# A change to a kernel

A Trainium2 kernel in raw Bass. Each change is traced through the code before it is run; then its result is given, and at the end why.

## The inputs

From the reference program:

~~~python
kernel_name = 'mk_sandwich_d1_jaxref_r8_631e5f'
~~~

The reference program's inputs, by name, type and shape:

~~~text
L0_attn_x: float32 [4, 512, 256]
L0_attn_Wq1: float32 [256, 128]
L0_attn_Wq2: float32 [128, 512]
L0_attn_Wk1: float32 [256, 128]
L0_attn_Wk2: float32 [128, 512]
L0_attn_Wv: float32 [256, 512]
L0_attn_Wo: float32 [512, 256]
L0_attn_norm_w: float32 [512]
L0_ffn_W1: float32 [6, 1024, 256]
L0_ffn_B1: float32 [6, 1024]
L0_ffn_W2: float32 [6, 256, 1024]
L0_ffn_B2: float32 [6, 256]
L0_ffn_LN_G: float32 [5, 256]
L0_ffn_LN_B: float32 [5, 256]
~~~

## The kernel

This version passes the check below. Parts that the changes do not touch are left out, as marked.

~~~python
import numpy as np
import concourse.bass as bass
from concourse import mybir
from contextlib import ExitStack
NT = 4
NB = 6
SPIN = 15
TAIL = 2
TOK = 512
TAIL = 2
LAG = 3
RING = 4
EARLY = 2
XR = 4
HR = 4
SR = 2
EPS_LN = 1e-5
EPS_RMS = 1e-6
A_AT = [0.0, 20.4, 55.5, 91.9]
A_LONG = [22.0, 31.5, 43.7, 43.1]
F_AT = 50.01
W_AT = 10.46
F_MIX = 5.97
F_STEP = 2.62
LASTS = {"sync": 0.45, "scalar": 0.62, "vector": 0.68, "gpsimd": 1.3, "tensor": 1.52,
         "_st": 0.41, "_mv": 0.16, "_nm": 0.6, "_rs": 1.05, "_ve": 0.22, "_ng": 0.22, "_nb": 0.22, "ms": 0.16,
         "turn": 0.6, "turned": 0.6, "zk": 0.84, "zq": 0.84, "rms": 0.6, "proj": 1.6, "ua": 1.07, "u": 0.62,
         "t1": 0.6, "t2": 0.72, "a": 0.73, "scan": 1.28, "olo": 0.8, "o": 0.68, "ssum": 1.36,
         "f_rs": 0.75, "f_nm": 0.41, "x1": 0.8, "ghi": 0.7, "gf": 0.66,
         "wp_hi": 1.06, "wv_hi": 1.06, "wo_hi": 1.06, "wq1_hi": 0.42, "wk1_hi": 0.42,
         "wp_lo": 1.45, "wq2_lo": 1.45, "wk2_lo": 1.45, "wv_lo": 2.4, "wo_lo": 2.4, "wq1_lo": 0.42, "wk1_lo": 0.8,
         "wo_scaled": 1.9, "wo_sum": 1.15, "wo_mean": 0.16, "bias": 0.23, "nw": 0.22,
         "sum1": 1.45, "sum2": 1.45, "mu": 0.27, "va": 0.27, "vae": 0.16, "rsd": 2.92, "nn": 0.74, "y": 0.74,
         "ft": 0.38, "inj": 1.9, "end": 1.6, "fin0": 0.41, "fin1": 0.75,
         "mhalf": 0.1, "quarter": 0.1, "half": 0.1, "one": 0.06, "warm": 2.9, "idle_in": 0.53, "spin": 5.7}
FREE = {"sync": 0.0, "scalar": 0.11, "vector": 0.09, "gpsimd": 0.05, "tensor": 0.16}
HOP = 0.07
LAND = 2.1
RATE = 2.4e5
def arrange(queues, ring_free, slot_free, moved):
    todo = {e: sorted(q, key=lambda o: (o[0], o[1])) for e, q in queues.items()}
    order = {e: [] for e in queues}
    clock = {e: 0.0 for e in queues}
    ends, issued = {}, set()
    banks, bank_of, prior = [None] * (RING + EARLY), {}, {}
    shut = set()
    slots, slot_of = [None] * XR, {}
    wire = 0.0
    def kept(who):
        if who[0] != "mm1":
            return shut
        last = who[1] == 4 * NB - 1
        return shut | set(range(RING - 2 if last else RING, RING + EARLY))
    def lasts(e, done):
        if done is None:
            return LASTS[e] if e != "gpsimd" else 0.69
        return LASTS.get(done[0], LASTS.get(done[0][-3:], LASTS[e]))
    def free(places, freed_by, but=()):
        found = None
        for i, who in enumerate(places):
            if i in but:
# ... lines 62 to 119 left out
        done = o[4]
# ... lines 121 to 150 left out
def f_key(g):
    return F_AT + F_MIX * min(g, 16) + F_STEP * max(g - 16, 0)
def sandwich(nc, x, wq1, wk1, wq2, wk2, wv, wo, nw, w1, b1, w2, b2, lng, lnb, ident_in, out):
    f32 = mybir.dt.float32
    f32r = mybir.dt.float32r
    ALU = mybir.AluOpType
    ACT = mybir.ActivationFunctionType
    ctx = ExitStack()
    with ctx:
        def sb(name, shape, dt=f32):
            return ctx.enter_context(nc.sbuf_tensor(name, shape, dt))
        X = sb("X", [128, NT, 4, 256])
        R = sb("R", [128, NT, 4, 256])
        XH = sb("XH", [128, XR, 2, TOK], f32r)
        XL = sb("XL", [128, XR, 2, TOK], f32r)
        WH = sb("WH", [128, 2, 4096], f32r)
        WL = sb("WL", [128, 2, 4096], f32r)
        STG = sb("STG", [128, SR, 1024])
        HH = sb("HH", [128, HR, TOK], f32r)
        HL = sb("HL", [128, HR, TOK], f32r)
        BS = sb("BS", [128, NB * 2])
        LG = sb("LG", [128, NB * 2 - 2])
        LB = sb("LB", [128, NB * 2 - 2])
        SA = sb("SA", [128, TOK])
        TB = sb("TB", [128, TOK])
        MB = sb("MB", [128, 2, TOK])
# ... lines 177 to 180 left out
        MU = sb("MU", [128, 16])
        VS = sb("VS", [128, 16])
        VN = sb("VN", [128, 16])
        RN = sb("RN", [128, 16])
        FB = sb("FB", [128, TOK])
        AB = sb("AB", [128, 2, TOK])
        KB = sb("KB", [128, 2, TOK])
        QB = sb("QB", [128, 4, TOK])
        SB = sb("SB", [128, 4, TOK])
        UH = sb("UH", [128, 2, TOK], f32r)
        UL = sb("UL", [128, 2, TOK], f32r)
        OH = sb("OH", [128, 2, TOK], f32r)
        OL = sb("OL", [128, 2, TOK], f32r)
        B1 = sb("B1", [128, NB * 8])
        NW = sb("NW", [128, 4])
        ID = sb("ID", [128, 128])
        ONE = sb("ONE", [128, 1])
        WARM = sb("WARM", [128, 1])
        QU = sb("QU", [128, 1])
        MH = sb("MH", [128, 16])
        ST = sb("ST", [128, NT, 4, 6])
        MV = sb("MV", [128, NT, 4, 2])
        VE = sb("VE", [128, NT, 4])
        RS = sb("RS", [128, NT, 4])
        MS = sb("MS", [128, NT, 4])
        NM = sb("NM", [128, NT, 4])
        NBS = sb("NBS", [128, NT, 4])
        HALF = sb("HALF", [128, 1])
        BK = [ctx.enter_context(nc.psum_tensor(f"BK{i}", [128, TOK], f32)) for i in range(8)]
        PA = [BK[6], BK[7]]
        ACC = [[BK[4], BK[5]], [BK[6], BK[7]]]
        SUMS = nc.dram_tensor("sums", (4 * NB, 2, 128, 16), f32, kind="Internal").ap()
        queues = {e: [] for e in ("sync", "scalar", "vector", "gpsimd", "tensor")}
        sems, place = {}, {}
        ring_free, slot_free = {}, {}
        bank_of, slot_of, moved = {}, {}, {}
        def op(engine, key, waits, emit, done=None, step=1):
            queues[engine].append((key, len(queues[engine]), waits, emit, done, step))
        def product(key, waits, emit, done, freed):
            ring_free[done] = freed
            op("tensor", key, [*waits, ("ring", done)], lambda e: emit(e, bank_of[done]), done)
        def load(key, dst, src, name, waits=(), engine="sync"):
            moved[name] = 4 * int(np.prod(dst.shape))
            op(engine, key, waits, lambda e: e.dma_start(dst, src), name, 16)
        AW = {"q1": 0, "k1": 256, "q2": 512, "k2": 1024, "v": 1536, "o": 2560}
        raw = {"q1": R[:, 3, 0, :], "k1": R[:, 3, 1, :],
               "q2": R[:, 3, 2:4, :].rearrange("p a n -> p (a n)"),
               "k2": R[:, 2, 0:2, :].rearrange("p a n -> p (a n)"),
               "v": R[:, 1, :, :].rearrange("p a n -> p (a n)"),
               "o": STG[:, 0, :]}
        size = {"q1": 256, "k1": 256, "q2": 512, "k2": 512, "v": 1024, "o": 1024}
        srcs = {"q1": wq1, "k1": wk1, "q2": wq2, "k2": wk2, "v": wv, "o": wo}
        for c in range(4):
            load(-100 + c, X[:, 0, c, :], x[0][:, c, :], (f"ldx0{c}",),
                 engine="sync" if c % 2 == 0 else "scalar")
        for w, key in (("q1", -97), ("k1", -96), ("q2", -93), ("k2", -92), ("v", -91)):
            load(key, raw[w], srcs[w], ("ldw_" + w,))
        load(-95, ID[:, :], ident_in, ("ldid",))
        for t in range(1, NT):
            load(-80 + t, X[:, t, :, :], x[t], (f"ldx{t}",))
        load(-85, NW[:, :], nw, ("ldnw",))
        load(-84, raw["o"], srcs["o"], ("ldw_o",))
        load(-70, B1[:, :], b1, ("ldb1",))
        load(-69, BS[:, :], b2, ("ldb2",))
        load(-68, LG[:, :], lng, ("ldlg",))
        load(-67, LB[:, :], lnb, ("ldlb",))
        op("vector", -100, [], lambda e: e.memset(ONE[:, :], 1.0), ("one",))
        op("gpsimd", -100, [], lambda e: e.memset(MH[:, :], -0.5), ("mhalf",))
        op("gpsimd", -99, [], lambda e: e.memset(QU[:, :], 0.25), ("quarter",))
        op("gpsimd", -98.9, [], lambda e: e.memset(HALF[:, :], 0.5), ("half",))
        op("gpsimd", -4, [("ldnw",)], lambda e: e.tensor_scalar(NW[:, :], NW[:, :], -1.0, 1.0, ALU.mult, ALU.mult), ("nw",))
        op("gpsimd", -98, [], lambda e: e.memset(OH[:, 0, :].bitcast(f32), 1.0), ("idle_in",))
        def spin(e):
            for i in range(SPIN):
                r = e.matmul(PA[1][:, :], OH[:, 0, 0:128], OH[:, 0, :], start=True, stop=True)
            return r
        op("tensor", -100, [("idle_in",)], spin, ("spin",))
        op("scalar", -96.5, [("one",)], lambda e: e.activation(WARM[:, :], ONE[:, :], ACT.Gelu), ("warm",))
        def split(key, src, hi, lo, name, ready, hi_waits=(), lo_waits=(), lo_engine="gpsimd"):
            op("scalar", key, [*ready, *hi_waits],
               lambda e: e.activation(hi, src, ACT.Copy), (name + "_hi",))
            op(lo_engine, key + 0.5, [(name + "_hi",), *ready, *lo_waits],
               lambda e: e.tensor_tensor(lo, src, hi.bitcast(f32), ALU.subtract), (name + "_lo",))
        for w, key in (("q1", -60), ("k1", -59), ("q2", -12.6), ("k2", -12.4), ("v", -12.2)):
            a, early = AW[w], w in ("q1", "k1")
            split(key, raw[w], WH[:, 1, a:a + size[w]], WL[:, 1, a:a + size[w]], "w" + w, [("ldw_" + w,)],
                  hi_waits=[("after", ("xhi", "l1", 0, 1))] if w == "v" else [],
                  lo_waits=[("f_nm", c) for c in range(4)], lo_engine="vector" if early else "gpsimd")
        op("gpsimd", -2, [("ldw_o",), ("nw",)],
           lambda e: e.tensor_tensor(STG[:, 0, :].rearrange("p (m n) -> p m n", m=4),
                                     STG[:, 0, :].rearrange("p (m n) -> p m n", m=4),
                                     NW[:, :].unsqueeze(2).to_broadcast([128, 4, 256]), ALU.mult),
           ("wo_scaled",))
        split(0.5, raw["o"], WH[:, 1, 2560:3584], WL[:, 1, 2560:3584], "wo", [("wo_scaled",)])
        def piece(p):
            b, i = (p - 1) // 4, (p - 1) % 4
            src = (w1 if i < 2 else w2)[b][:, (i % 2) * 1024:(i % 2) * 1024 + 1024]
            return b, i, src, 1024 * i
        for p in range(1, 1 + 4 * NB):
# ... lines 280 to 282 left out
            else:
                key = f_key(32 * (b - 1)) + 12.0 + 14.0 * i
                if b == 1:
                    key = A_AT[3] + A_LONG[3] + 8.0 + 12.0 * i
            slot = p % SR
            freed = []
            if p >= SR:
                prev = p - SR
                freed = [("wo_lo",)] if prev == 0 else [("wp_lo", prev, 0), ("wp_lo", prev, 1)]
            load(key - 12 if b else -60 + i, STG[:, slot, :], src, (f"ldp{slot}", p), freed)
            if b == 0:
# ... lines 294 to 308 left out
           lambda e: e.tensor_tensor(BS[:, 2:], BS[:, 2:], LB[:, :], ALU.add), ("bias",))
        def feat(t, k):
            return R[:, t, :, k * 128:(k + 1) * 128]
        def by_chunk(ap):
            return ap.rearrange("p (c m) -> p c m", c=4)
        def stats(key, name, t, src, ready, gap=0.0):
            for c in range(4):
                op("vector", key + gap * c, [w for w in ready(c)],
                   lambda e, c=c: e.bn_stats(ST[:, t, c, :], src(c)), (name + "_st", t, c))
            for c in range(4):
                op("vector", key + gap * 4 + 0.01 * c, [(name + "_st", t, c)],
                   lambda e, c=c: e.bn_aggr(MV[:, t, c, :], ST[:, t, c, :]), (name + "_mv", t, c))
            every = [(name + "_mv", t, c) for c in range(4)]
            if name == "l2":
                op("gpsimd", key + gap * 4 + 0.5, [*every, ("ms", t)],
                   lambda e: e.tensor_tensor(VE[:, t, :], MV[:, t, :, 1], MS[:, t, :], ALU.add), (name + "_ve", t))
            else:
                op("gpsimd", key + gap * 4 + 0.5, every,
                   lambda e: e.tensor_scalar(VE[:, t, :], MV[:, t, :, 1], EPS_LN, 1.0, ALU.add, ALU.mult),
                   (name + "_ve", t))
            op("gpsimd", key + gap * 4 + 0.55, every,
               lambda e: e.tensor_scalar(NM[:, t, :], MV[:, t, :, 0], -1.0, 1.0, ALU.mult, ALU.mult), (name + "_ng", t))
            op("gpsimd", key + gap * 4 + 0.6, [(name + "_ve", t), ("mhalf",)],
               lambda e: e.tensor_tensor(RS[:, t, :], VE[:, t, :], MH[:, 0:4], ALU.pow),
               (name + "_rs", t))
            op("gpsimd", key + gap * 4 + 0.7, [(name + "_rs", t), (name + "_ng", t)],
               lambda e: e.tensor_tensor(NBS[:, t, :], NM[:, t, :], RS[:, t, :], ALU.mult), (name + "_nb", t))
        def norm(key, name, t, dst, src, gap=0.0, extra=()):
            for c in range(4):
                op("scalar", key + gap * c, [(name + "_nb", t), (name + "_rs", t), *extra],
                   lambda e, c=c: e.activation(dst[:, c, :], src(c), ACT.Identity, bias=NBS[:, t, c:c + 1],
                                               scale=RS[:, t, c:c + 1]),
                   (name + "_nm", t, c))
        def first_norm(K, src, ready):
            for c in range(4):
                op("vector", K + 0.4 * c, ready(c), lambda e, c=c: e.bn_stats(ST[:, 0, c, :], src(c)), ("f_st", c))
                op("vector", K + 0.4 * c + 0.2, [("f_st", c)],
                   lambda e, c=c: e.bn_aggr(MV[:, 0, c, :], ST[:, 0, c, :]), ("f_mv", c))
            for h in range(2):
                two = slice(2 * h, 2 * h + 2)
                op("gpsimd", K + 1 + h, [("f_mv", 2 * h), ("f_mv", 2 * h + 1)],
                   lambda e, two=two: e.tensor_scalar(VE[:, 0, two], MV[:, 0, two, 1], EPS_LN, 1.0, ALU.add, ALU.mult),
                   ("f_ve", h))
                op("gpsimd", K + 1.2 + h, [("f_ve", h), ("mhalf",)],
                   lambda e, two=two: e.tensor_tensor(RS[:, 0, two], VE[:, 0, two], MH[:, 0:2], ALU.pow), ("f_rs", h))
            for c in range(4):
                op("vector", K + 2 + c, [("f_rs", c // 2), ("f_mv", c)],
                   lambda e, c=c: e.tensor_scalar(R[:, 0, c, :], src(c), MV[:, 0, c, 0:1], RS[:, 0, c:c + 1],
                                                  ALU.subtract, ALU.mult), ("f_nm", c))
            slot_free["l1", 0] = ("v", 0, 3)
            for k in range(2):
                def tr(e, bank, cs, k=k):
                    for c in cs:
                        m = e.transpose(bank[:, c * 128:(c + 1) * 128], R[:, 0, c, k * 128:(k + 1) * 128], ID[:, :])
                    return m
                ev = ("turn", "l1", 0, k)
                product(K + 4 + 0.1 * k, [("f_nm", 0), ("f_nm", 1), ("ldid",)],
                        lambda e, bank, tr=tr: tr(e, bank, (0, 1)), ev, ("xlo", "l1", 0, k))
                op("tensor", K + 6 + 0.1 * k, [("f_nm", 2), ("f_nm", 3), ("after", ev)],
                   lambda e, tr=tr, ev=ev: tr(e, bank_of[ev], (2, 3)), ("turned", k))
                op("scalar", K + 6.5 + 0.1 * k, [("turned", k), ("slot", "l1", 0)],
                   lambda e, k=k, ev=ev: e.activation(XH[:, slot_of["l1", 0], k, :], bank_of[ev][:, :], ACT.Copy),
                   ("xhi", "l1", 0, k))
                op("vector", K + 7 + 0.1 * k, [("xhi", "l1", 0, k), ("slot", "l1", 0)],
                   lambda e, k=k, ev=ev: e.tensor_tensor(XL[:, slot_of["l1", 0], k, :], bank_of[ev][:, :],
                                                         XH[:, slot_of["l1", 0], k, :].bitcast(f32), ALU.subtract),
                   ("xlo", "l1", 0, k))
        def turn(key, name, t, ready, last_use, gap=1.2):
            slot_free[name, t] = last_use
            for k in range(2):
                def tr(e, bank, k=k):
                    for c in range(4):
                        m = e.transpose(bank[:, c * 128:(c + 1) * 128], R[:, t, c, k * 128:(k + 1) * 128], ID[:, :])
                    return m
                ev = ("turn", name, t, k)
                product(key + gap * k, [*ready, ("ldid",)], tr, ev, ("xlo", name, t, k))
                op("scalar", key + gap * k + 0.8, [ev, ("slot", name, t)],
                   lambda e, k=k, ev=ev: e.activation(XH[:, slot_of[name, t], k, :], bank_of[ev][:, :], ACT.Copy),
                   ("xhi", name, t, k))
                if name == "l3":
                    op("scalar", key + gap * k + 1.3, [ev, ("after", ("xhi", name, t, k))],
                       lambda e, k=k, ev=ev: e.activation(feat(t, k), by_chunk(bank_of[ev][:, :]), ACT.Copy),
                       ("xn", t, k))
                op("vector", key + gap * k + 1.5,
                   [("xhi", name, t, k), ("slot", name, t)] + ([("xn", t, k)] if name == "l3" else []),
                   lambda e, k=k, ev=ev: e.tensor_tensor(XL[:, slot_of[name, t], k, :], bank_of[ev][:, :],
                                                         XH[:, slot_of[name, t], k, :].bitcast(f32), ALU.subtract),
                   ("xlo", name, t, k))
        def xt(name, t, k):
            return XH[:, slot_of[name, t], k, :], XL[:, slot_of[name, t], k, :]
        def mm3(e, dst, pairs, first=True, last=True, fresh=None):
            todo = []
            for (sh, sl), (mh, ml) in pairs:
                todo += [(sl, mh), (sh, ml), (sh, mh)]
            for i, (s, m) in enumerate(todo):
                r = e.matmul(dst, s, m, start=first and i == 0, stop=last and i == len(todo) - 1)
            return r
        def w_att(name, a, n):
            a += AW[name]
            return WH[:, 1, a:a + n], WL[:, 1, a:a + n]
        for t in range(NT):
            A, LONG = A_AT[t], A_LONG[t]
            def x_of(c, t=t):
                return X[:, t, c, :]
            def p_of(c):
                return PA[c // 2][:, (c % 2) * 256:(c % 2) * 256 + 256]
            x_in = (lambda c: [(f"ldx0{c}",)]) if t == 0 else (lambda c, t=t: [(f"ldx{t}",)])
# ... lines 416 to 418 left out
            else:
                stats(A - 16, "l1", t, x_of, x_in, 0.5)
                norm(A - 11, "l1", t, R[:, t], x_of, 0.5, raw_done)
                turn(A - 7.5, "l1", t, [("l1_nm", t, c) for c in range(4)], ("v", t, 3))
            for q in range(2):
                w = ("q1", "k1")[q]
                ev = ("u", t, q)
                half = ("ua", t, q)
                def up_hi(e, bank, w=w, t=t):
                    for k in range(2):
                        (wh, wl), (xh, xl) = w_att(w, 128 * k, 128), xt("l1", t, k)
                        e.matmul(bank[:, :], wl, xh, start=(k == 0), stop=False)
                        r = e.matmul(bank[:, :], wh, xh, start=False, stop=False)
                    return r
                def up_lo(e, w=w, t=t, half=half):
                    for k in range(2):
                        (wh, wl), (xh, xl) = w_att(w, 128 * k, 128), xt("l1", t, k)
                        r = e.matmul(bank_of[half][:, :], wh, xl, start=False, stop=(k == 1))
                    return r
                product(A - 3 + q, [("xhi", "l1", t, k) for k in range(2)] + [(f"w{w}_lo",)], up_hi, half, ("ulo", t, q))
                op("tensor", A - 2.9 + q, [("xlo", "l1", t, k) for k in range(2)] + [("after", half)], up_lo, ev)
                ufree = [] if t < 1 else [("zq" if q == 0 else "zk", t - 1, 3)]
                op("scalar", A - 2 + q, [ev, *ufree],
                   lambda e, q=q, half=half: e.activation(UH[:, q, :], bank_of[half][:, :], ACT.Copy), ("uhi", t, q))
                op("vector", A - 1.4 + q, [("uhi", t, q), *ufree],
                   lambda e, q=q, half=half: e.tensor_tensor(UL[:, q, :], bank_of[half][:, :],
                                                             UH[:, q, :].bitcast(f32), ALU.subtract), ("ulo", t, q))
            for m in range(4):
                ev = ("zq", t, m)
                product(A + 0.8 * m, [("ulo", t, 0), ("wq2_lo",)] + ([("after", ("v", t - 1, 3))] if t else []),
                        lambda e, bank, m=m: mm3(e, bank[:, :], [(w_att("q2", 128 * m, 128), (UH[:, 0, :], UL[:, 0, :]))]),
                        ev, ("q", t, m))
                used = [(n, t - 1, m) for n in ("osq", "ohi", "olo")] if t else []
                op("scalar", A + 0.9 + 0.8 * m, [ev, *used],
                   lambda e, m=m, ev=ev: e.activation(QB[:, m, :], bank_of[ev][:, :], ACT.Tanh, scale=0.5), ("tq", t, m))
                op("vector", A + 1.6 + 0.8 * m, [("tq", t, m), ev],
                   lambda e, m=m, ev=ev: e.scalar_tensor_tensor(QB[:, m, :], QB[:, m, :], 1.0, bank_of[ev][:, :],
                                                                ALU.add, ALU.mult), ("q", t, m))
            for m in range(4):
                M = A + 2.0 + (LONG - 2) / 4 * m
                i = 4 * t + m
                p = i % 2
                def before(name, d=2, i=i):
                    return [(name, (i - d) // 4, (i - d) % 4)] if i >= d else []
                zk, v = ("zk", t, m), ("v", t, m)
# ... lines 464 to 492 left out
                def proj(e, p=p, m=m):
                    wh, wl = w_att("o", 256 * m, 256)
                    for c in range(4):
                        oh, ol = (h[:, p, c * 128:(c + 1) * 128] for h in (OH, OL))
                        dst = PA[c // 2][:, (c % 2) * 256:(c % 2) * 256 + 256]
                        for i, (s, w) in enumerate(((ol, wh), (oh, wl), (oh, wh))):
                            r = e.matmul(dst, s, w, start=(m == 0 and c % 2 == 0 and i == 0),
                                         stop=(m == 3 and i == 2), skip_group_check=True)
                    return r
                op("tensor", M + 8.8, [("olo", t, m), ("ohi", t, m), ("wo_lo",)]
                   + ([("after", ("proj", t, m - 1))] if m else [("l2_nm", t - 1, c) for c in range(4)] if t else []), proj, ("proj", t, m))
            for m in range(1, 4):
                op("gpsimd", A + 2.0 + (LONG - 2) / 4 * m + 8.6,
                   [("osq", t, m), ("osq", t, 0) if m == 1 else ("ssum", t, m - 1)],
                   lambda e, m=m: e.tensor_tensor(SB[:, 0, :], SB[:, 0, :], SB[:, m, :], ALU.add), ("ssum", t, m))
            def rms(e, bank):
                for c in range(4):
                    r = e.matmul(bank[:, c:c + 1], SB[:, 0, c * 128:(c + 1) * 128], ONE[:, :],
                                 start=(c == 0), stop=True, skip_group_check=True)
                return r
            Z = M + 9.5
            product(Z, [("ssum", t, 3), ("one",)], rms, ("rms", t), ("ms", t))
            op("vector", Z + 0.3, [("rms", t)],
               lambda e, t=t: e.tensor_scalar(MS[:, t, :], bank_of["rms", t][:, 0:4], EPS_LN / 512, 16 * EPS_RMS * EPS_LN,
                                              ALU.mult, ALU.add), ("ms", t))
            stats(Z + 1, "l2", t, p_of, lambda c, t=t: [("proj", t, m) for m in range(4)], 0.4)
            norm(Z + 4.5, "l2", t, R[:, t], p_of, 0.3, [("turned", k) if t == 0 else ("turn", "l1", t, k) for k in range(2)])
            for c in range(4):
                op("gpsimd", Z + 5.5 + 0.6 * c, [("l2_nm", t, c)],
                   lambda e, t=t, c=c: e.tensor_tensor(X[:, t, c, :], X[:, t, c, :], R[:, t, c, :], ALU.add),
                   ("x1", t, c))
            stats(Z + 7, "l3", t, x_of, lambda c, t=t: [("x1", t, c)], 0.4)
            norm(Z + 11.5, "l3", t, R[:, t], x_of, 0.3, [("x1", t, c) for c in range(4)])
            turn(Z + 13, "l3", t, [("l3_nm", t, c) for c in range(4)], ("mm1", t, 7))
        def gather(key, n, s, part, whole, ready, free):
            put, got = (f"put{s + 1}", n), (f"got{s + 1}", n)
            load(key, SUMS[n, s], part, put, [ready])
            src = SUMS[n, s].rearrange("(g q) b -> q g b", g=4)
            for h in range(4):
                load(key + 2.5 + 0.1 * h, whole[32 * h:32 * h + 32], src, got if h == 3 else (f"{got[0]}{'abc'[h]}", n),
                     [put, *free])
        def layer_norm(E, n, b, t):
            p, name = n % 2, f"f{b}"
            def before(*names):
                return [(x[:-1], n - 1, 1) if x in ("nn1", "ctr1") else (x, n - 1) for x in names if n]
            op("gpsimd", E + 1.5, [("y", n, 0), ("y", n, 1), *before("tr2")],
               lambda e: e.tensor_tensor(by_chunk(SA[:, :]), feat(t, 0), feat(t, 1), ALU.add), ("sum1", n))
            op("vector", E + 3.2, [("sum1", n), *before("red2")], lambda e: e.transpose(TB[:, :], SA[:, :]), ("tr1", n))
            op("vector", E + 3.9, [("tr1", n)],
               lambda e: e.tensor_reduce(P1[:, p, :], TB[:, :].rearrange("p (b f) -> p b f", f=32),
                                         mybir.AxisListType.X, ALU.add), ("red1", n))
            gather(E + 4.8, n, 0, P1[:, p, :], G1[:, p], ("red1", n), before("tot1"))
            op("vector", E + 9.8, [("got1", n), *before("mub")],
# ... lines 546 to 574 left out
            for k in range(2):
                g, s = LG[:, 2 * b + k:2 * b + k + 1], LB[:, 2 * b + k:2 * b + k + 1]
                op("vector", E + 26.2 + 0.7 * k, [("rsb", n), ("ldlg",), ("sqr", n, k)],
                   lambda e, k=k, g=g: e.scalar_tensor_tensor(feat(t, k), feat(t, k), g, by_chunk(MB[:, 1, :]),
                                                              ALU.mult, ALU.mult), ("nn", n, k))
                op("scalar", E + 27 + 0.7 * k, [("nn", n, k), ("ldlb",), ("slot" if k else "give", name, t)],
                   lambda e, k=k, s=s: e.activation(by_chunk(XH[:, slot_of[name, t], k, :]), feat(t, k),
                                                    ACT.Identity, bias=s), ("xhi", name, t, k))
                op("vector", E + 27.8 + 0.7 * k, [("xhi", name, t, k)],
                   lambda e, k=k, s=s: e.scalar_tensor_tensor(
                       by_chunk(XL[:, slot_of[name, t], k, :]), feat(t, k), s,
                       by_chunk(XH[:, slot_of[name, t], k, :].bitcast(f32)), ALU.add, ALU.subtract),
                   ("xlo", name, t, k))
        END = [ACC[0][0], ACC[0][1], BK[RING - 2], BK[RING - 1]]
        ends = []
        def inject(K, n, t, b):
            for k in range(2):
                op("scalar", K - 12 + 0.7 * k, [("xlo", f"f{b - 1}", t, k), ("bias",), ("ldb2",)],
                   lambda e, k=k: e.activation(feat(t, k), feat(t, k), ACT.Identity,
                                               bias=BS[:, 2 * b + k:2 * b + k + 1]), ("res", k))
            def put(e):
                for c in range(4):
                    for k in range(2):
                        r = e.matmul(END[c][:, 128 * k:128 * k + 128], feat(t, k)[:, c, :], ID[:, :],
                                     start=(k == 0), stop=False, skip_group_check=True)
                return r
            op("tensor", K, [("res", 0), ("res", 1), *(("z_nm", n - 2, c) for c in range(4)),
                             ("claim", RING - 2), ("claim", RING - 1)], put, ("inj", n))
        def last_tile(E, n, t, b):
            done = [(x, n, j) for j in range(8 - TAIL, 8) for x in ("hlo", "ghi")]
            done += [("wp_lo", 3 + 4 * b + i, h) for i in range(2) for h in range(2)]
            for c in range(4):
                def both(e, c=c):
                    for f in ends[8 - TAIL:]:
                        r = f(e, chunks=(c,))
                    return r
                K = E + 1.4 * c
                op("tensor", E - 2 + 0.5 * c, [*done, ("after", ("mm2", n, 7 - TAIL) if c == 0 else ("end", c - 1))],
                   both, ("end", c))
                half = AB[:, c // 2, 256 * (c % 2):256 * (c % 2) + 256]
                op("vector", K + 0.4, [("end", c)], lambda e, c=c: e.bn_stats(ST[:, t, c, :], END[c][:, 0:256]), ("z_st", n, c))
                op("vector", K + 0.5, [("z_st", n, c)], lambda e, c=c: e.bn_aggr(MV[:, t, c, :], ST[:, t, c, :]), ("z_mv", n, c))
                op("gpsimd", K + 0.8, [("z_mv", n, c)],
                   lambda e, c=c: e.tensor_scalar(VE[:, t, c:c + 1], MV[:, t, c, 1:2], EPS_LN, 1.0, ALU.add, ALU.mult),
                   ("z_ve", n, c))
                op("gpsimd", K + 0.9, [("z_ve", n, c), ("mhalf",)],
                   lambda e, c=c: e.tensor_tensor(RS[:, t, c:c + 1], VE[:, t, c:c + 1], MH[:, 0:1], ALU.pow),
                   ("z_rs", n, c))
                op("scalar", K + 0.8, [("z_mv", n, c)],
                   lambda e, c=c: e.activation(MS[:, t, c:c + 1], MV[:, t, c, 0:1], ACT.Copy, scale=-1.0), ("z_ng", c))
                op("scalar", K + 0.9, [("z_ng", c), ("end", c)],
                   lambda e, c=c, half=half: e.activation(half, END[c][:, 0:256], ACT.Identity, bias=MS[:, t, c:c + 1]),
                   ("z_ct", c))
                op("vector", K + 2.0, [("z_ct", c), ("z_rs", n, c), ("inj", n)],
                   lambda e, c=c, half=half: e.scalar_tensor_tensor(R[:, t, c, :], half, RS[:, t, c:c + 1], X[:, t, c, :],
                                                                    ALU.mult, ALU.add), ("fin0", t, c))
                load(K + 3, out[t][:, c, :], R[:, t, c, :], ("stored", t, c), [("fin0", t, c)])
        for n in range(4 * NB):
            b, t = n // 4, n % 4
            src = "l3" if b == 0 else f"f{b - 1}"
            acc = 0 if n < 2 else (n + 1) % 2
            for j in range(8):
                g = 8 * n + j
                K = f_key(g)
                def at(name, d, g=g):
                    return [(name, (g - d) // 8, (g - d) % 8)] if g >= d else []
                ev = ("mm1", n, j)
                if j == 0:
                    steps2 = []
                def mm1(e, bank, b=b, t=t, j=j, src=src):
                    return mm3(e, bank[:, :], [((WH[:, b % 2, 1024 * k + 128 * j:1024 * k + 128 * j + 128],
                                                 WL[:, b % 2, 1024 * k + 128 * j:1024 * k + 128 * j + 128]),
                                                xt(src, t, k)) for k in range(2)])
                product(K, [("xlo", src, t, 1), *(("wp_lo", 1 + 4 * b + i, h) for i in range(2) for h in range(2))], mm1, ev, ("hlo", n, j))
                hs = g % HR
                bias = B1[:, 8 * b + j:8 * b + j + 1]
                op("scalar", K + 1.5, [("mm1", n, j), *at("mm2", HR), ("ldb1",)],
                   lambda e, ev=ev, hs=hs, bias=bias: e.activation(HH[:, hs, :], bank_of[ev][:, :], ACT.Gelu, bias=bias),
                   ("ghi", n, j))
                op("scalar", K + 2.2, [("mm1", n, j), ("after", ("ghi", n, j))],
                   lambda e, ev=ev, bias=bias: e.activation(bank_of[ev][:, :], bank_of[ev][:, :], ACT.Gelu, bias=bias),
                   ("gf", n, j))
                op("vector", K + 2.9, [("gf", n, j), ("ghi", n, j), *at("mm2", HR)],
                   lambda e, ev=ev, hs=hs: e.tensor_tensor(HL[:, hs, :], bank_of[ev][:, :], HH[:, hs, :].bitcast(f32),
                                                           ALU.subtract), ("hlo", n, j))
                def mm2(e, b=b, j=j, hs=hs, acc=acc):
                    for k in range(2):
                        a = 2048 + 256 * j + 128 * k
                        wh, wl = WH[:, b % 2, a:a + 128], WL[:, b % 2, a:a + 128]
                        for i, (w, h) in enumerate(((wl, HH), (wh, HH), (wh, HL))):
                            r = e.matmul(ACC[acc][k][:, :], w, h[:, hs, :], start=(j == 0 and i == 0),
                                         stop=(j == 7 and i == 2))
                    return r
                def by_token(e, chunks=range(4), b=b, j=j, hs=hs):
                    a = 2048 + 256 * j
                    wh, wl = WH[:, b % 2, a:a + 256], WL[:, b % 2, a:a + 256]
                    for c in chunks:
                        hh, hl = (h[:, hs, c * 128:(c + 1) * 128] for h in (HH, HL))
                        for i, (h, w) in enumerate(((hh, wl), (hh, wh), (hl, wh))):
                            r = e.matmul(END[c][:, 0:256], h, w, start=False, stop=(j == 7 and i == 2),
                                         skip_group_check=True)
                    return r
# ... lines 677 to 692 left out
            E = f_key(8 * n + 7 + LAG) + 3.0
# ... lines 694 to 704 left out
            def token(c, acc=acc):
                return ACC[acc][c // 2][:, (c % 2) * 256:(c % 2) * 256 + 256]
            for c in range(4):
                def tr(e, t=t, c=c, token=token):
                    for k in range(2):
                        m = e.transpose(token(c)[:, 128 * k:128 * k + 128], feat(t, k)[:, c, :], ID[:, :])
                    return m
                K = E + 2 + 1.3 * c
# ... lines 713 to 735 left out
        bank_of.update((d, BK[i]) for d, i in banks.items())
        slot_of.update(slots)
        owner = {}
        for e, q in order.items():
            for key, _, waits, emit, done, step in q:
# ... lines 741 to 743 left out
                if s not in sems:
                    sems[s] = [ctx.enter_context(nc.semaphore("s_" + s)), 0]
# ... lines 746 to 749 left out
        def resolve(w):
            return prior[w] if w[0] in ("ring", "slot", "claim", "give") else None if w[0] == "after" else w
        def issue(eng, name):
            seen = {}
            for key, _, waits, emit, done, step in order[name]:
                for w in waits:
                    w = resolve(w)
# ... lines 757 to 763 left out
                if done is not None:
                    last.then_inc(sems[done[0]][0], step)
        block = ctx.enter_context(nc.Block())
        @block.sync
        def _(eng):
            issue(eng, "sync")
        @block.scalar
        def _(eng):
            issue(eng, "scalar")
        @block.vector
        def _(eng):
            issue(eng, "vector")
        @block.gpsimd
        def _(eng):
            issue(eng, "gpsimd")
        @block.tensor
        def _(eng):
            issue(eng, "tensor")
def kernel(**inputs):
# ... lines 783 to 804 left out
    for name, v in feat.items():
        v = np.ascontiguousarray(v)
        arrays[f"in_{name}"] = v
        args.append(nc.dram_tensor(f"in_{name}", v.shape, mybir.dt.from_np(v.dtype), kind="ExternalInput").ap())
    out = nc.dram_tensor("out_0", (4, 128, 4, 256), mybir.dt.float32, kind="ExternalOutput").ap()
# ... lines 810 to 814 left out
~~~

## The check

Each version is built for the chip and then run in the instruction-level simulator with its race detector on. The run must end, and the outputs must be finite and agree with the reference within bounds. A version can fail by a data race, a semaphore race, a deadlock, NaN or inf, wrong values, a read of memory that it has not written, or a refusal by the build. The simulator fills memory that was never written with NaN and refuses most reads of bytes that still belong to an earlier tile.

## Change 1, to the kernel above

~~~diff
--- before.py
+++ after.py
@@ -4,10 +4,9 @@
 from contextlib import ExitStack
 NT = 4
 NB = 6
-SPIN = 15
-TAIL = 2
+SPIN = 13
+TAIL = 3
 TOK = 512
-TAIL = 2
 LAG = 3
 RING = 4
 EARLY = 2
@@ -31,8 +30,8 @@
          "wp_lo": 1.45, "wq2_lo": 1.45, "wk2_lo": 1.45, "wv_lo": 2.4, "wo_lo": 2.4, "wq1_lo": 0.42, "wk1_lo": 0.8,
          "wo_scaled": 1.9, "wo_sum": 1.15, "wo_mean": 0.16, "bias": 0.23, "nw": 0.22,
          "sum1": 1.45, "sum2": 1.45, "mu": 0.27, "va": 0.27, "vae": 0.16, "rsd": 2.92, "nn": 0.74, "y": 0.74,
-         "ft": 0.38, "inj": 1.9, "end": 1.6, "fin0": 0.41, "fin1": 0.75,
-         "mhalf": 0.1, "quarter": 0.1, "half": 0.1, "one": 0.06, "warm": 2.9, "idle_in": 0.53, "spin": 5.7}
+         "ft": 0.38, "inj": 1.9, "end": 0.52, "part": 0.52, "z_vs": 0.2, "z_ng": 0.2, "z_ct": 0.47, "z_rs": 0.55, "eps": 0.1, "fin0": 0.41, "fin1": 0.75,
+         "mhalf": 0.1, "quarter": 0.1, "half": 0.1, "one": 0.06, "warm": 2.9, "idle_in": 0.53, "spin": 5.3, "xhi_a": 0.38, "xlo_a": 0.4, "up_b": 0.39, "up_c": 0.39, "up_d": 0.39, "up_e": 0.39}
 FREE = {"sync": 0.0, "scalar": 0.11, "vector": 0.09, "gpsimd": 0.05, "tensor": 0.16}
 HOP = 0.07
 LAND = 2.1
@@ -206,6 +205,7 @@
         NM = sb("NM", [128, NT, 4])
         NBS = sb("NBS", [128, NT, 4])
         HALF = sb("HALF", [128, 1])
+        EPS = sb("EPS", [128, 1])
         BK = [ctx.enter_context(nc.psum_tensor(f"BK{i}", [128, TOK], f32)) for i in range(8)]
         PA = [BK[6], BK[7]]
         ACC = [[BK[4], BK[5]], [BK[6], BK[7]]]
@@ -247,6 +247,7 @@
         op("vector", -100, [], lambda e: e.memset(ONE[:, :], 1.0), ("one",))
         op("gpsimd", -100, [], lambda e: e.memset(MH[:, :], -0.5), ("mhalf",))
         op("gpsimd", -99, [], lambda e: e.memset(QU[:, :], 0.25), ("quarter",))
+        op("gpsimd", 60, [], lambda e: e.memset(EPS[:, :], EPS_LN), ("eps",))
         op("gpsimd", -98.9, [], lambda e: e.memset(HALF[:, :], 0.5), ("half",))
         op("gpsimd", -4, [("ldnw",)], lambda e: e.tensor_scalar(NW[:, :], NW[:, :], -1.0, 1.0, ALU.mult, ALU.mult), ("nw",))
         op("gpsimd", -98, [], lambda e: e.memset(OH[:, 0, :].bitcast(f32), 1.0), ("idle_in",))
@@ -264,7 +265,7 @@
         for w, key in (("q1", -60), ("k1", -59), ("q2", -12.6), ("k2", -12.4), ("v", -12.2)):
             a, early = AW[w], w in ("q1", "k1")
             split(key, raw[w], WH[:, 1, a:a + size[w]], WL[:, 1, a:a + size[w]], "w" + w, [("ldw_" + w,)],
-                  hi_waits=[("after", ("xhi", "l1", 0, 1))] if w == "v" else [],
+                  hi_waits=[("after", ("xhi", "l1", 0, 1))] if w in ("k2", "v") else [],
                   lo_waits=[("f_nm", c) for c in range(4)], lo_engine="vector" if early else "gpsimd")
         op("gpsimd", -2, [("ldw_o",), ("nw",)],
            lambda e: e.tensor_tensor(STG[:, 0, :].rearrange("p (m n) -> p m n", m=4),
@@ -356,23 +357,49 @@
                    lambda e, c=c: e.tensor_scalar(R[:, 0, c, :], src(c), MV[:, 0, c, 0:1], RS[:, 0, c:c + 1],
                                                   ALU.subtract, ALU.mult), ("f_nm", c))
             slot_free["l1", 0] = ("v", 0, 3)
-            for k in range(2):
-                def tr(e, bank, cs, k=k):
-                    for c in cs:
-                        m = e.transpose(bank[:, c * 128:(c + 1) * 128], R[:, 0, c, k * 128:(k + 1) * 128], ID[:, :])
-                    return m
-                ev = ("turn", "l1", 0, k)
-                product(K + 4 + 0.1 * k, [("f_nm", 0), ("f_nm", 1), ("ldid",)],
-                        lambda e, bank, tr=tr: tr(e, bank, (0, 1)), ev, ("xlo", "l1", 0, k))
-                op("tensor", K + 6 + 0.1 * k, [("f_nm", 2), ("f_nm", 3), ("after", ev)],
-                   lambda e, tr=tr, ev=ev: tr(e, bank_of[ev], (2, 3)), ("turned", k))
-                op("scalar", K + 6.5 + 0.1 * k, [("turned", k), ("slot", "l1", 0)],
-                   lambda e, k=k, ev=ev: e.activation(XH[:, slot_of["l1", 0], k, :], bank_of[ev][:, :], ACT.Copy),
-                   ("xhi", "l1", 0, k))
-                op("vector", K + 7 + 0.1 * k, [("xhi", "l1", 0, k), ("slot", "l1", 0)],
-                   lambda e, k=k, ev=ev: e.tensor_tensor(XL[:, slot_of["l1", 0], k, :], bank_of[ev][:, :],
-                                                         XH[:, slot_of["l1", 0], k, :].bitcast(f32), ALU.subtract),
-                   ("xlo", "l1", 0, k))
+            for h in range(2):
+                part = slice(256 * h, 256 * h + 256)
+                hi, lo = (("xhi", "l1", 0), ("xlo", "l1", 0)) if h else (("xhi_a", 0), ("xlo_a", 0))
+                for k in range(2):
+                    ev = ("turn", "l1", 0, k)
+                    def tr(e, bank, h=h, k=k):
+                        for c in (2 * h, 2 * h + 1):
+                            m = e.transpose(bank[:, c * 128:(c + 1) * 128], R[:, 0, c, k * 128:(k + 1) * 128], ID[:, :])
+                        return m
+                    ready = [("f_nm", 2 * h), ("f_nm", 2 * h + 1)]
+                    if h == 0:
+                        product(K + 4 + 0.1 * k, [*ready, ("ldid",)], tr, ev, ("xlo", "l1", 0, k))
+                    else:
+                        op("tensor", K + 6 + 0.1 * k, [*ready, ("after", ev)],
+                           lambda e, tr=tr, ev=ev: tr(e, bank_of[ev]), ("turned", k))
+                    op("scalar", K + 4.5 + 2 * h + 0.1 * k, [("turned", k) if h else ev, ("slot", "l1", 0)],
+                       lambda e, k=k, ev=ev, part=part: e.activation(XH[:, slot_of["l1", 0], k, part], bank_of[ev][:, part],
+                                                                     ACT.Copy), (*hi, k))
+                    op("vector", K + 5 + 2 * h + 0.1 * k, [(*hi, k), ("slot", "l1", 0)],
+                       lambda e, k=k, ev=ev, part=part: e.tensor_tensor(XL[:, slot_of["l1", 0], k, part], bank_of[ev][:, part],
+                                                                        XH[:, slot_of["l1", 0], k, part].bitcast(f32),
+                                                                        ALU.subtract), (*lo, k))
+        def first_up(K, q):
+            w = ("q1", "k1")[q]
+            half, ev = ("ua", 0, q), ("u", 0, q)
+            def some(what, h, first=False, last=False):
+                part = slice(256 * h, 256 * h + 256)
+                def emit(e, bank=None):
+                    bank = bank_of[half] if bank is None else bank
+                    for k in range(2):
+                        (wh, wl), (xh, xl) = w_att(w, 128 * k, 128), xt("l1", 0, k)
+                        s, m = {"hh": (wh, xh), "lh": (wl, xh), "hl": (wh, xl)}[what]
+                        r = e.matmul(bank[:, part], s, m[:, part], start=first and k == 0, stop=last and k == 1,
+                                     skip_group_check=True)
+                    return r
+                return emit
+            product(K, [("xhi_a", 0, k) for k in range(2)] + [(f"w{w}_hi",)], some("hh", 0, True), half, ("ulo", 0, q))
+            op("tensor", K + 0.3, [("xhi", "l1", 0, k) for k in range(2)] + [("after", half)], some("hh", 1), ("up_b", q))
+            op("tensor", K + 0.4, [("xlo_a", 0, k) for k in range(2)] + [("after", half)], some("hl", 0), ("up_c", q))
+            op("tensor", K + 0.5, [(f"w{w}_lo",), ("after", half), ("after", ("xhi_a", 0, 1))], some("lh", 0), ("up_d", q))
+            op("tensor", K + 0.6, [(f"w{w}_lo",), ("after", ("up_b", q))], some("lh", 1), ("up_e", q))
+            op("tensor", K + 0.7, [("xlo", "l1", 0, k) for k in range(2)] + [("after", (f"up_{x}", q)) for x in "bcde"],
+               some("hl", 1, last=True), ev)
         def turn(key, name, t, ready, last_use, gap=1.2):
             slot_free[name, t] = last_use
             for k in range(2):
@@ -435,8 +462,11 @@
                         (wh, wl), (xh, xl) = w_att(w, 128 * k, 128), xt("l1", t, k)
                         r = e.matmul(bank_of[half][:, :], wh, xl, start=False, stop=(k == 1))
                     return r
-                product(A - 3 + q, [("xhi", "l1", t, k) for k in range(2)] + [(f"w{w}_lo",)], up_hi, half, ("ulo", t, q))
-                op("tensor", A - 2.9 + q, [("xlo", "l1", t, k) for k in range(2)] + [("after", half)], up_lo, ev)
+                if t == 0:
+                    first_up(A - 3 + q, q)
+                else:
+                    product(A - 3 + q, [("xhi", "l1", t, k) for k in range(2)] + [(f"w{w}_lo",)], up_hi, half, ("ulo", t, q))
+                    op("tensor", A - 2.9 + q, [("xlo", "l1", t, k) for k in range(2)] + [("after", half)], up_lo, ev)
                 ufree = [] if t < 1 else [("zq" if q == 0 else "zk", t - 1, 3)]
                 op("scalar", A - 2 + q, [ev, *ufree],
                    lambda e, q=q, half=half: e.activation(UH[:, q, :], bank_of[half][:, :], ACT.Copy), ("uhi", t, q))
@@ -601,23 +631,24 @@
             op("tensor", K, [("res", 0), ("res", 1), *(("z_nm", n - 2, c) for c in range(4)),
                              ("claim", RING - 2), ("claim", RING - 1)], put, ("inj", n))
         def last_tile(E, n, t, b):
-            done = [(x, n, j) for j in range(8 - TAIL, 8) for x in ("hlo", "ghi")]
-            done += [("wp_lo", 3 + 4 * b + i, h) for i in range(2) for h in range(2)]
+            steps = []
+            weights = [("wp_lo", 3 + 4 * b + i, h) for i in range(2) for h in range(2)]
+            before = ("mm2", n, 7 - TAIL)
+            for j, c in [(5, 0), (6, 0), (5, 1), (7, 0), (6, 1), (7, 1)] + [(j, c) for c in (2, 3) for j in (5, 6, 7)]:
+                ev = ("end", c) if j == 7 else ("part", j, c)
+                op("tensor", E - 2.4 + 0.36 * len(steps), [("hlo", n, j), ("ghi", n, j), *weights, ("after", before)],
+                   lambda e, j=j, c=c: ends[j](e, chunks=(c,)), ev)
+                steps.append(ev)
+                before = ev
             for c in range(4):
-                def both(e, c=c):
-                    for f in ends[8 - TAIL:]:
-                        r = f(e, chunks=(c,))
-                    return r
                 K = E + 1.4 * c
-                op("tensor", E - 2 + 0.5 * c, [*done, ("after", ("mm2", n, 7 - TAIL) if c == 0 else ("end", c - 1))],
-                   both, ("end", c))
                 half = AB[:, c // 2, 256 * (c % 2):256 * (c % 2) + 256]
                 op("vector", K + 0.4, [("end", c)], lambda e, c=c: e.bn_stats(ST[:, t, c, :], END[c][:, 0:256]), ("z_st", n, c))
                 op("vector", K + 0.5, [("z_st", n, c)], lambda e, c=c: e.bn_aggr(MV[:, t, c, :], ST[:, t, c, :]), ("z_mv", n, c))
-                op("gpsimd", K + 0.8, [("z_mv", n, c)],
-                   lambda e, c=c: e.tensor_scalar(VE[:, t, c:c + 1], MV[:, t, c, 1:2], EPS_LN, 1.0, ALU.add, ALU.mult),
-                   ("z_ve", n, c))
-                op("gpsimd", K + 0.9, [("z_ve", n, c), ("mhalf",)],
+                op("scalar", K + 0.7, [("z_mv", n, c), ("eps",)],
+                   lambda e, c=c: e.activation(VE[:, t, c:c + 1], MV[:, t, c, 1:2], ACT.Identity, bias=EPS[:, :]),
+                   ("z_vs", c))
+                op("gpsimd", K + 0.9, [("z_vs", c), ("mhalf",)],
                    lambda e, c=c: e.tensor_tensor(RS[:, t, c:c + 1], VE[:, t, c:c + 1], MH[:, 0:1], ALU.pow),
                    ("z_rs", n, c))
                 op("scalar", K + 0.8, [("z_mv", n, c)],
@@ -625,7 +656,8 @@
                 op("scalar", K + 0.9, [("z_ng", c), ("end", c)],
                    lambda e, c=c, half=half: e.activation(half, END[c][:, 0:256], ACT.Identity, bias=MS[:, t, c:c + 1]),
                    ("z_ct", c))
-                op("vector", K + 2.0, [("z_ct", c), ("z_rs", n, c), ("inj", n)],
+                op("vector", K + 2.0, [("z_ct", c), ("z_rs", n, c), ("inj", n),
+                                      *([("after", ("z_mv", n, min(c + 2, 3)))])],
                    lambda e, c=c, half=half: e.scalar_tensor_tensor(R[:, t, c, :], half, RS[:, t, c:c + 1], X[:, t, c, :],
                                                                     ALU.mult, ALU.add), ("fin0", t, c))
                 load(K + 3, out[t][:, c, :], R[:, t, c, :], ("stored", t, c), [("fin0", t, c)])
~~~

### Trace

1. The diff in order.
   - `SPIN` 15 to 13, `TAIL` 2 to 3; new duration entries in `LASTS`.
   - New SBUF `EPS` [128, 1], filled on gpsimd at key 60, event `("eps",)`.
   - `wk2_hi` gets an "after" entry.
   - `first_norm`: transposes, `XH` and `XL` writes of tile 0 go by halves of 256 columns; new events `xhi_a`, `xlo_a`.
   - `first_up`: the q1/k1 products of tile 0 become six pieces, `ua`, `up_b` to `up_e`, `u`.
   - `last_tile`: twelve (j, c) steps on `END[c]`, events `part` and `end`; VE is written by scalar as `z_vs`; `z_ve` goes away; `fin0` gets an "after" entry.

2. SPIN. The spin writes BK7 with start and stop true, from `OH[:, 0]`, after `idle_in`. Thirteen trips instead of fifteen touch the same bytes, and no wait counts them.

3. Names in `first_up`. For q=0, w="q1", and `f"w{w}_hi"` is "wq1_hi", the event `split` raises on scalar. Piece `hh` reads only `wh` and `xh`, so the dropped `_lo` wait is not needed there. `up_d` and `up_e` read `wl` and both wait for `wq1_lo`. `up_c` reads `XL` columns 0:256 and waits for `xlo_a` k=0,1. The last piece reads `XL` 256:512 and waits for `xlo` k=0,1.

4. Do the "after" entries hide a missing semaphore? `resolve` turns "after" into None, so it gives queue position only. `up_d` reads `XH` 0:256 without its own real wait. It stands after `ua` on the tensor queue, and `ua` waited for `xhi_a` k=0 and 1. `up_e` stands after `up_b`, which waited for `xhi` k=0 and 1. Both reads are covered by a wait already met on the same queue.

5. Accumulation bits. `ua` k=0 has start=True on columns 0:256. The Trainium skill's PSUM page says such a matmul clears the whole 2 KiB bank's bits, then sets those of its own columns. Its k=1 adds. Then `up_b` k=0 meets clear bits at 256:512 and overwrites, and k=1 adds. `up_c`, `up_d` add on 0:256. `up_e` comes after `up_b` and adds, as does the last piece. If `up_c` goes before `up_b`, columns 256:512 are still clear, so the result holds. Each half gets three products times two k: hh, lh, hl, the former set. No second start falls in the bank.

6. Evacuation. `uhi` waits for `("u", 0, q)`, queued after all of `b, c, d, e`. Matmuls complete in program order, so that one event covers every piece. The bank is freed by `("ulo", 0, q)`, unchanged.

7. Transpose bank. `product` for h=0 writes columns 0:256; h=1 writes 256:512 with `("after", ev)`. Scalar may now read columns 0:256 as `xhi_a` after `ev`. Is anything between that read and the tensor write `turned` in the same bank? `turned` waits only for `f_nm` 2 and 3. So a TensorE write and a ScalarE read of one bank, in disjoint columns, are not ordered by a semaphore. Likewise vector's `xlo_a` can meet scalar's `xhi` read. The bytes never overlap: columns 0:256 against 256:512. On silicon the PSUM page calls this a collision, since the bank and quadrants are shared. Whether it is flagged depends on whether the detector works by bank or by bytes.

8. Does the printed code elsewhere tell which? Non-last tiles transpose into `token(c)`, two tokens to one ACC bank, at keys 1.3 apart per c; the readers and their waits are left out. `END` uses one bank per chunk, which avoids the pattern there. The evidence is divided. In time, `f_nm` 2 and 3 are vector ops directly after `f_nm` 0 and 1, so overlap is likely if a bank rule applies.

9. Bank free of the turn. It is freed by `xlo` (h=1), at K+7; `xlo_a` is at K+5 on the same vector queue. `xlo_a` depends on `xhi_a`, which depends on the earlier transpose. `arrange` is partly left out, so the placing is not shown in full, but both keys and dependencies put `xlo_a` first. `XH` and `XL` slot columns are written once each, and later users wait on the second half.

10. Last tile, n=23, g=184 to 191. TAIL=3 makes j=5, 6, 7 run one chunk at a time in `last_tile`. HH slots are g%4: 189 is 1, 190 is 2, 191 is 3; j=4 uses slot 0. `ghi` of g=191 waits for `mm2` of g=187, j=3, which is still among j=0 to 4. No printed wait asks for `mm2` of j=5 or more. `ends[j]` is indexed as before by `ends[8 - TAIL:]`; its filling is left out.

11. Order (5,0),(6,0),(5,1),(7,0),(6,1),(7,1), then c=2 and 3. Each step waits for `hlo`, `ghi` of its j and the four `wp_lo`. For each c, j=7 comes last and is `("end", c)`. `z_st` for c=0 reads BK4 while the tensor writes BK5, BK2 or BK3, so these are separate banks.

12. VE on scalar. ACT computes Identity of variance plus EPS, and the [128, 1] bias is legal. It waits for `z_mv` and `eps`; gpsimd's pow waits for `z_vs`. The older gpsimd read of `VE[:, 3]`, for l3, precedes `l3_nm`, which scalar waited for through `l3_rs`. The write is ordered. Printed readers of `z_ve` are gone with it.

13. `fin0` c=0 is after `z_mv` 2, c=1 to 3 after `z_mv` 3. `z_mv` depends on `end` only, never on `fin0`, so no cycle. `wk2_hi` after `xhi` k=1: that needs `turned`, which needs `f_nm` and not k2, so no cycle either.

14. Weighing: sums, waits and order hold. The riskiest new access is scalar's `xhi_a` read beside the `turned` write in one bank. Its bytes are separated by `part` and closed by `ev`, but by bank nothing closes it. The forecast is a pass, with a bank conflict as the main rival.

Verdict before the run: it passes the check (chance of passing: 66 in 100).

### Result

The version failed with a data race.

~~~text
PsumBankConflict: PSUM bank conflict (core 0): Activation READ(BK0) and the earlier PE WRITE(BK0) both use PSUM bank 0, partitions 0-31, and nothing orders them: the earlier instruction is PE instruction #19 and engine Activation is only synchronized with PE instructions through #15.
Prior Instruction I-4714 :  PE Matmult out=[dt.float32@BK0_set+384:[[512, 128], [1, 128]]] in=[dt.float32@ID_set:[[128, 128], [1, 128]], dt.float32@R_set+768:[[4096, 128], [1, 128]]] start_tensor_calc=True stop_tensor_calc=True is_transpose=True tile_size=(128, 128) tile_position=(0, 0)  update:S[s_turned]++1
Current Instruction I-500 : ACT Activation wait:S[s_turn]>=1 out=[dt.float32r@XH_set:[[4096, 128], [1, 256]]] in=[dt.float32@BK0_set:[[512, 128], [1, 256]], 0, 1, 0] func=ActivationFunctionType.Copy  update:S[s_xhi_a]++1
~~~

## Trying a fix

Step 7 found this: Activation #I-500, `xhi_a` k=0, reads BK0 after `turn`, while PE #19, I-4714 (`turned`, +384), writes BK0. PE is synchronized only through #15. Separate ring banks per half cure this and the `xlo_a` pairs without making the second transposes wait for readers.

~~~diff
--- before.py
+++ after.py
@@ -362,5 +362,5 @@
                 hi, lo = (("xhi", "l1", 0), ("xlo", "l1", 0)) if h else (("xhi_a", 0), ("xlo_a", 0))
                 for k in range(2):
-                    ev = ("turn", "l1", 0, k)
+                    ev = ("turned", k) if h else ("turn", "l1", 0, k)
                     def tr(e, bank, h=h, k=k):
                         for c in (2 * h, 2 * h + 1):
@@ -368,10 +368,7 @@
                         return m
                     ready = [("f_nm", 2 * h), ("f_nm", 2 * h + 1)]
-                    if h == 0:
-                        product(K + 4 + 0.1 * k, [*ready, ("ldid",)], tr, ev, ("xlo", "l1", 0, k))
-                    else:
-                        op("tensor", K + 6 + 0.1 * k, [*ready, ("after", ev)],
-                           lambda e, tr=tr, ev=ev: tr(e, bank_of[ev]), ("turned", k))
-                    op("scalar", K + 4.5 + 2 * h + 0.1 * k, [("turned", k) if h else ev, ("slot", "l1", 0)],
+                    behind = [("after", ("turn", "l1", 0, k))] if h else []
+                    product(K + 4 + 2 * h + 0.1 * k, [*ready, ("ldid",), *behind], tr, ev, (*lo, k))
+                    op("scalar", K + 4.5 + 2 * h + 0.1 * k, [ev, ("slot", "l1", 0)],
                        lambda e, k=k, ev=ev, part=part: e.activation(XH[:, slot_of["l1", 0], k, part], bank_of[ev][:, part],
                                                                      ACT.Copy), (*hi, k))
~~~

Each half now has its own bank; its scalar read waits for the transpose and its vector read for the scalar one, and reuse waits for that vector read. Four transpose banks and two for `ua` make six, which is `RING + EARLY`. The remaining risks are the placing in left-out lines of `arrange` and a second fault in `first_up` or `last_tile`. Neither shows in the printed waits, so a pass is likelier. Chance of passing: 80 in 100.

The patched version passed the check.

The run confirms that giving each half its own `product` clears the reported conflict; the patched version was not run on a chip. That each half gets a separate bank rests on lines of `arrange` that are left out. If a bank is used again, the "ring" wait of its next `product` is meant to order that use after the vector read that frees it. The patch cures the fault and adds no wait of scalar or vector on the other half. In exchange, tile 0's transposes ask for a ring bank four times where two requests served. "PE is synchronized only through #15" reverses the message: Activation is synchronized with PE only through #15.

## Why change 1 failed

The deciding rule, from the message and the Trainium skill's PSUM page, is bank × quadrant, not bytes: two engines' accesses to one bank and quadrant need an order even in disjoint columns. Before the change `xhi` waited for `("turned", k)`, which comes after both writes of the bank.

A chip would be harmed when the accesses overlap: the page measured errors and wrong reads for a TensorE write beside a ScalarE read, disjoint columns included.

The trace in hindsight. Step 7 found the exact pair and stated that no semaphore orders it, then left the outcome open with "Whether it is flagged depends on whether the detector works by bank or by bytes." The check's text does not say how PSUM is judged, but the Trainium skill's PSUM page says to guard by bank × quadrant, not by address.

Step 8's "The evidence is divided" rests on lines whose readers it admits are left out. They cannot outweigh that rule. The removed line `[("turned", k), ("slot", "l1", 0)]` showed the protection being dropped for the first half.

Step 9's claim that "both keys and dependencies put `xlo_a` first" is false in its second half. `xlo` depends on `xhi` and `turned`, and neither depends on `xhi_a` or `xlo_a`, so only the keys and the placing by `arrange` put `xlo_a` ahead.

Step 14's "waits and order hold" is false for the transpose bank, as its own "by bank nothing closes it" admits. The forecast then ranked a conflict already established below a pass.

Step 7's second suspicion was also real by the PSUM page: `xlo_a` on vector and the second `xhi` on scalar read one bank with nothing ordering them. The message does not name it. Step 7 missed a third pair: vector's `xlo_a` read and the `turned` write also share the bank with nothing ordering them. The patched version lacks both pairs, since each half has its own `product`, freed by its own vector read, and that read waits for scalar's read of the same half.

To carry over. When a PSUM evacuation is split into column halves, check that any two accesses by different engines to the same bank and quadrant are ordered, a read against a read included. Disjoint columns do not separate them; an order through semaphores, or another bank or quadrant, does.
